# Layer 1 schedule: stagger of three steps between groups, statistics moved into per-position buffers, new look-ahead distances

A Trainium2 kernel in raw Bass, reviewed for correctness before it was run.

## The reference

~~~python
import numpy as np
import jax
import jax.numpy as jnp
def _softmax(x, axis=-1):
    return jax.nn.softmax(x, axis=axis)
def _gelu(x):
    return jax.nn.gelu(x, approximate=True)
def _silu(x):
    return jax.nn.silu(x)
def _sigmoid(x):
    return jax.nn.sigmoid(x)
def _layernorm(x, axis=-1, eps=1e-05):
    m = jnp.mean(x, axis=axis, keepdims=True)
    v = jnp.var(x, axis=axis, keepdims=True)
    return (x - m) / jnp.sqrt(v + eps)
def _scatter_add(tgt, idx, src, axis=0):
    return tgt.at[idx].add(src)
def _segment_sum(src, seg, n):
    return jax.ops.segment_sum(src, seg, n)
kernel_name = 'mk_adj_preln_d4_adj_r2_6878c0'
def setup_inputs(seed: int=0):
    np.random.seed(seed)
    _w = jnp.asarray
    def _rec_inputs():
        import jax
        import jax.numpy as jnp
        _gk = jax.random.key(seed)
        x = 7.22e-05 + 1 * jax.random.normal(jax.random.fold_in(_gk, 1), (128, 128, 128), jnp.float32)
        _a = jax.random.bernoulli(jax.random.fold_in(_gk, 2), 0.03125, (128, 128, 128))
        _a = jnp.logical_or(_a, jnp.swapaxes(_a, -1, -2))
        _a = jnp.logical_or(_a, jnp.eye(128, dtype=bool))
        _af = _a.astype(jnp.float32)
        _af = _af * jax.random.uniform(jax.random.fold_in(_gk, 3), (128, 128, 128), jnp.float32, 0.05, 1)
        adj = _af
        _nm = jnp.ones((128, 128), dtype=bool)
        nodemask = jnp.where(_nm, 1.0, 0.0).astype(jnp.float32)
        return (x, adj, nodemask)
    x, adj, nodemask = _rec_inputs()
    def _L0_gnn_setup():
        import jax, jax.numpy as jnp
        import numpy as np
        B, N, F_IN, F_OUT = (32, 512, 128, 128)
        EPS = 1e-08
        key = jax.random.key(seed)
        k1, k2, k3 = jax.random.split(key, 3)
        x = jax.random.normal(k1, (B, N, F_IN), dtype=jnp.float32)
        adj = jax.random.uniform(k2, (B, N, N), dtype=jnp.float32)
        fan_in, fan_out = (2 * F_IN, F_OUT)
        limit = float(np.sqrt(6.0 / (fan_in + fan_out)))
        weight = jax.random.uniform(k3, (2 * F_IN, F_OUT), minval=-limit, maxval=limit, dtype=jnp.float32)
        bias = jnp.zeros((F_OUT,), dtype=jnp.float32)
        return {'x': x, 'adj': adj, 'weight': weight, 'bias': bias}
    _L0_gnn_all = _L0_gnn_setup()
    _L0_gnn_in = {k: v for k, v in _L0_gnn_all.items() if k in ('weight', 'bias')}
    del _L0_gnn_all
    def _L1_gnn_setup():
        import jax, jax.numpy as jnp
        import numpy as np
        B, N, D, C, L = (64, 256, 128, 128, 5)
        EDGE_P = 0.02
        def _gru_cell(m, h, w_ih, w_hh, b_ih, b_hh):
            gi = m @ w_ih.T + b_ih
            gh = h @ w_hh.T + b_hh
            i_r, i_z, i_n = jnp.split(gi, 3, axis=-1)
            h_r, h_z, h_n = jnp.split(gh, 3, axis=-1)
            r = jax.nn.sigmoid(i_r + h_r)
            z = jax.nn.sigmoid(i_z + h_z)
            n = jnp.tanh(i_n + r * h_n)
            return (1.0 - z) * n + z * h
        key = jax.random.key(seed)
        ks = jax.random.split(key, 8)
        x = jax.random.normal(ks[0], (B, N, D), dtype=jnp.float32)
        adj = (jax.random.uniform(ks[1], (B, N, N)) < EDGE_P).astype(jnp.float32)
        mask = jnp.ones((B, N), dtype=jnp.float32)
        s = 1.0 / np.sqrt(C).astype(np.float32)
        weight = jax.random.uniform(ks[2], (L, C, C), minval=-s, maxval=s, dtype=jnp.float32)
        w_ih = jax.random.uniform(ks[3], (3 * C, C), minval=-s, maxval=s, dtype=jnp.float32)
        w_hh = jax.random.uniform(ks[4], (3 * C, C), minval=-s, maxval=s, dtype=jnp.float32)
        b_ih = jax.random.uniform(ks[5], (3 * C,), minval=-s, maxval=s, dtype=jnp.float32)
        b_hh = jax.random.uniform(ks[6], (3 * C,), minval=-s, maxval=s, dtype=jnp.float32)
        return dict(x=x, adj=adj, mask=mask, weight=weight, w_ih=w_ih, w_hh=w_hh, b_ih=b_ih, b_hh=b_hh)
    _L1_gnn_all = _L1_gnn_setup()
    _L1_gnn_in = {k: v for k, v in _L1_gnn_all.items() if k in ('weight', 'w_ih', 'w_hh', 'b_ih', 'b_hh')}
    del _L1_gnn_all
    def _L2_gnn_setup():
        import jax, jax.numpy as jnp
        import numpy as np
        LN_EPS = 1e-05
        key = jax.random.key(seed)
        k1, k2, k3, k4 = jax.random.split(key, 4)
        B, N, F, O = (8, 1024, 128, 128)
        x = jax.random.normal(k1, (B, N, F), dtype=jnp.float32)
        adj = jax.random.uniform(k2, (B, N, N), dtype=jnp.float32)
        gamma = jnp.ones((F,), jnp.float32)
        beta = jnp.zeros((F,), jnp.float32)
        W_self = jax.random.normal(k3, (F, O), dtype=jnp.float32) * (1.0 / np.sqrt(F))
        W_neigh = jax.random.normal(k4, (F, O), dtype=jnp.float32) * (1.0 / np.sqrt(F))
        return {'x': x, 'adj': adj, 'gamma': gamma, 'beta': beta, 'W_self': W_self, 'W_neigh': W_neigh}
    _L2_gnn_all = _L2_gnn_setup()
    _L2_gnn_in = {k: v for k, v in _L2_gnn_all.items() if k in ('gamma', 'beta', 'W_self', 'W_neigh')}
    del _L2_gnn_all
    def _L3_gnn_setup():
        import jax, jax.numpy as jnp
        import numpy as np
        D_IN = 128
        D_HID = 256
        key = jax.random.key(seed)
        k1, k2, k3, k4, k5, k6 = jax.random.split(key, 6)
        x = jax.random.normal(k1, (8, 2048, D_IN), dtype=jnp.float32)
        adj = jax.random.uniform(k2, (8, 2048, 2048), dtype=jnp.float32)
        s1 = 1.0 / np.sqrt(D_IN)
        s2 = 1.0 / np.sqrt(D_HID)
        W1 = jax.random.uniform(k3, (D_IN, D_HID), dtype=jnp.float32, minval=-s1, maxval=s1)
        b1 = jax.random.uniform(k4, (D_HID,), dtype=jnp.float32, minval=-s1, maxval=s1)
        W2 = jax.random.uniform(k5, (D_HID, D_IN), dtype=jnp.float32, minval=-s2, maxval=s2)
        b2 = jax.random.uniform(k6, (D_IN,), dtype=jnp.float32, minval=-s2, maxval=s2)
        eps = jnp.zeros((1,), dtype=jnp.float32)
        return {'x': x, 'adj': adj, 'eps': eps, 'W1': W1, 'b1': b1, 'W2': W2, 'b2': b2}
    _L3_gnn_all = _L3_gnn_setup()
    _L3_gnn_in = {k: v for k, v in _L3_gnn_all.items() if k in ('eps', 'W1', 'b1', 'W2', 'b2')}
    del _L3_gnn_all
    return {'x': x, 'adj': adj, 'nodemask': nodemask, 'L0_gnn_weight': _L0_gnn_in['weight'], 'L0_gnn_bias': _L0_gnn_in['bias'], 'L1_gnn_weight': _L1_gnn_in['weight'], 'L1_gnn_w_ih': _L1_gnn_in['w_ih'], 'L1_gnn_w_hh': _L1_gnn_in['w_hh'], 'L1_gnn_b_ih': _L1_gnn_in['b_ih'], 'L1_gnn_b_hh': _L1_gnn_in['b_hh'], 'L2_gnn_gamma': _L2_gnn_in['gamma'], 'L2_gnn_beta': _L2_gnn_in['beta'], 'L2_gnn_W_self': _L2_gnn_in['W_self'], 'L2_gnn_W_neigh': _L2_gnn_in['W_neigh'], 'L3_gnn_eps': _L3_gnn_in['eps'], 'L3_gnn_W1': _L3_gnn_in['W1'], 'L3_gnn_b1': _L3_gnn_in['b1'], 'L3_gnn_W2': _L3_gnn_in['W2'], 'L3_gnn_b2': _L3_gnn_in['b2']}
def reference(x, adj, nodemask, L0_gnn_weight, L0_gnn_bias, L1_gnn_weight, L1_gnn_w_ih, L1_gnn_w_hh, L1_gnn_b_ih, L1_gnn_b_hh, L2_gnn_gamma, L2_gnn_beta, L2_gnn_W_self, L2_gnn_W_neigh, L3_gnn_eps, L3_gnn_W1, L3_gnn_b1, L3_gnn_W2, L3_gnn_b2):
    import jax
    import jax.numpy as jnp
    def _L0_gnn_ref(x, adj, weight, bias):
        import jax, jax.numpy as jnp
        import numpy as np
        B, N, F_IN, F_OUT = (32, 512, 128, 128)
        EPS = 1e-08
        adj_norm = adj / (jnp.sum(adj, axis=-1, keepdims=True) + EPS)
        h_neigh = jnp.einsum('bnm,bmf->bnf', adj_norm, x)
        h_concat = jnp.concatenate([x, h_neigh], axis=-1)
        h = jnp.einsum('bnk,ko->bno', h_concat, weight) + bias
        return jax.nn.relu(h)
    def _L1_gnn_ref(x, adj, mask, weight, w_ih, w_hh, b_ih, b_hh):
        import jax, jax.numpy as jnp
        import numpy as np
        B, N, D, C, L = (64, 256, 128, 128, 5)
        EDGE_P = 0.02
        def _gru_cell(m, h, w_ih, w_hh, b_ih, b_hh):
            gi = m @ w_ih.T + b_ih
            gh = h @ w_hh.T + b_hh
            i_r, i_z, i_n = jnp.split(gi, 3, axis=-1)
            h_r, h_z, h_n = jnp.split(gh, 3, axis=-1)
            r = jax.nn.sigmoid(i_r + h_r)
            z = jax.nn.sigmoid(i_z + h_z)
            n = jnp.tanh(i_n + r * h_n)
            return (1.0 - z) * n + z * h
        A = (adj != 0).astype(x.dtype)
        h = x
        for l in range(weight.shape[0]):
            m = jnp.einsum('bnd,de->bne', h, weight[l])
            agg = jnp.einsum('bij,bid->bjd', A, m)
            h = _gru_cell(agg, h, w_ih, w_hh, b_ih, b_hh)
        return h * mask[..., None]
    def _L2_gnn_ref(x, adj, gamma, beta, W_self, W_neigh):
        import jax, jax.numpy as jnp
        import numpy as np
        LN_EPS = 1e-05
        mu = jnp.mean(x, axis=-1, keepdims=True)
        var = jnp.mean(jnp.square(x - mu), axis=-1, keepdims=True)
        xn = (x - mu) * jax.lax.rsqrt(var + LN_EPS) * gamma + beta
        d_out = jnp.sum(adj, axis=1)
        d_in = jnp.sum(adj, axis=2)
        s_out = jnp.where(d_out != 0, jax.lax.rsqrt(d_out), 0.0)
        s_in = jnp.where(d_in != 0, jax.lax.rsqrt(d_in), 0.0)
        A_norm = s_out[:, :, None] * adj * s_in[:, None, :]
        eye = jnp.eye(adj.shape[1], dtype=adj.dtype)
        L = eye[None, :, :] - A_norm
        neighbor = jnp.einsum('bij,bjf->bif', L, xn)
        pre = xn @ W_self + neighbor @ W_neigh
        return jax.nn.softplus(pre)
    def _L3_gnn_ref(x, adj, eps, W1, b1, W2, b2):
        import jax, jax.numpy as jnp
        import numpy as np
        D_IN = 128
        D_HID = 256
        aggregated = jnp.einsum('bnm,bmd->bnd', adj, x)
        h = (1.0 + eps) * x + aggregated
        h = jax.nn.relu(h @ W1 + b1)
        return h @ W2 + b2
    h = jnp.maximum(_layernorm(x, axis=-1), 0.0)
    x = x + _L0_gnn_ref(h, adj, L0_gnn_weight, L0_gnn_bias)
    h = jnp.maximum(_layernorm(x, axis=-1), 0.0)
    x = x + _L1_gnn_ref(h, adj, nodemask, L1_gnn_weight, L1_gnn_w_ih, L1_gnn_w_hh, L1_gnn_b_ih, L1_gnn_b_hh)
    h = jnp.maximum(_layernorm(x, axis=-1), 0.0)
    x = x + _L2_gnn_ref(h, adj, L2_gnn_gamma, L2_gnn_beta, L2_gnn_W_self, L2_gnn_W_neigh)
    h = jnp.maximum(_layernorm(x, axis=-1), 0.0)
    x = x + _L3_gnn_ref(h, adj, L3_gnn_eps, L3_gnn_W1, L3_gnn_b1, L3_gnn_W2, L3_gnn_b2)
    return x
_drawn_inputs = setup_inputs
def setup_inputs(seed=0):
    import zlib
    import numpy as np
    out = dict(_drawn_inputs(seed))
    spreads = {'L0_gnn_bias': (0.0, 0.1), 'L2_gnn_gamma': (1.0, 0.2), 'L2_gnn_beta': (0.0, 0.1)}
    factors = {'L3_gnn_b1': 6.214, 'L3_gnn_b2': 2.856}
    for name, (base, spread) in spreads.items():
        noise = np.random.default_rng([zlib.crc32(name.encode()), seed]).standard_normal(out[name].shape)
        drawn = base * np.exp(spread * noise) if base else spread * noise
        out[name] = jnp.asarray(drawn.astype(out[name].dtype))
    for name, factor in factors.items():
        out[name] = (out[name] * factor).astype(out[name].dtype)
    return out
~~~

## The kernel before

This version passed the check below.

Parts that the change does not touch are left out, as marked.

~~~python
from contextlib import ExitStack
import concourse.bass as bass
from concourse import mybir
from concourse.alu_op_type import AluOpType as ALU
F32 = mybir.dt.float32
F16 = mybir.dt.float16
I32 = mybir.dt.int32
ACT = mybir.ActivationFunctionType
AX = mybir.AxisListType.X
P = 128
GRAPHS = 128
GB = 4
RING = 4
NG = GRAPHS // GB
W = GB * P
LAYERS = 5
GATES = 3
LN_EPS = 1e-5
ROW_EPS = 1e-8
SH = 32.0
SW = 256.0
SLOTS = 4
QUAD = LAYERS * SLOTS
STAGGER = QUAD // SLOTS
EMPTY = sum(STAGGER * j // SLOTS for j in range(SLOTS))
SCRATCH = 7
RAW_AHEAD, MOMENTS_AHEAD, ROOT_AHEAD, CENTRE_AHEAD, ROWS_AHEAD = 9, 8, 7, 6, 5
NQ = NG // SLOTS
def after(eng, sem, value):
    if not (isinstance(value, int) and value <= 0):
        eng.wait_ge(sem, value)
def staggered(eng, stages, then=(), shift=0):
    def plain(part, t):
        for lag, stage in part:
            if 0 <= t - lag < NG:
                stage((t - lag) // RING, (t - lag) % RING)
    def head_of(part):
        head = max(lag for lag, _ in part) + RING
        return head + -head % RING
    def looped(part):
        head = head_of(part)
        with eng.Fori(0, (NG - head) // RING) as i:
            for u in range(RING):
                for lag, stage in part:
                    k = head + u - lag
                    stage(i + k // RING, k % RING)
    for t in range(head_of(stages)):
# ... lines 48 to 57 left out
def at_ticks(tasks):
    def stage(q, b):
        if isinstance(q, int) and RING * q + b in tasks:
            tasks[RING * q + b]()
    return 0, stage
def dma_count(q, b, back):
    return (b - back) % RING, 16 * (q + (b - back) // RING + 1)
def cols(tile, g, j=None):
    return tile[:, bass.ds(g * W, W)] if j is None else tile[:, bass.ds(g * W + j * P, P)]
def graphs(ap):
    return ap.rearrange("p (b d) -> p b d", b=GB)
def statistics(nc, dve, x_of, stats, stats_done, mv, moments_done, var, var_ready, nth):
    def raw():
        for j in range(GB):
            last = nc.vector.bn_stats(stats[:, j, :], x_of(j))
        last.then_inc(stats_done, 1)
    def moments():
        dve.wait_ge(stats_done, nth)
        nc.vector.nop(nofuse=True)
        for j in range(GB):
            last = nc.vector.bn_aggr(mv[:, j, :], stats[:, j, :])
        last.then_inc(moments_done, 1)
    def variance():
        dve.wait_ge(moments_done, nth)
        nc.vector.tensor_scalar(var, mv[:, :, 1], LN_EPS, None, ALU.add).then_inc(var_ready, 1)
    return raw, moments, variance
def per_node(ap):
    return ap.to_broadcast([P, GB, P])
def layer0(nc, c):
    x, adjT, pattern, sums = c["x"], c["adjT"], c["pattern"], c["sums"]
    with ExitStack() as ctx:
        sb = lambda name, shape, dt=F32: ctx.enter_context(nc.sbuf_tensor(name, shape, dt))
        sem = lambda name: ctx.enter_context(nc.semaphore(name))
        ring = lambda name, n, shape, dt=F32: [sb(f"l0_{name}{b}", shape, dt) for b in range(n)]
        ps = lambda name, shape: ctx.enter_context(nc.psum_tensor(name, shape, F32))
# ... lines 93 to 142 left out
        def _(sp):
# ... lines 144 to 163 left out
            def keep(q, b):
                g = RING * q + b
                sp.wait_ge(aT_done, g + 1)
                nc.sync.nop(nofuse=True)
                sp.dma_start(graphs(cols(adjT, g)), aT[b % 2][:]).then_inc(kept[b], 16)
            staggered(sp, [(5, keep), (0, load), at_ticks({0: load_weights, RING + 6: scratch_free})])
            for b in range(RING):
                sp.wait_ge(kept[b], 16 * NG // RING)
        @block.gpsimd
        def _(pool):
            def centre(q, b):
                g = RING * q + b
                pool.wait_ge(var_ready, g + 1)
                nc.gpsimd.tensor_tensor(rstd[b][:], var[b % 2][:], c["minus_half"][:], ALU.pow)\
                  .then_inc(rstd_ready, 1)
                after(pool, rows_turned, g - 3)
                nc.gpsimd.tensor_tensor(hn[b][:], graphs(cols(x, g)), per_node(mv[b % 2][:, :, 0:1]),
                                        ALU.subtract).then_inc(centred, 1)
            def add_bias(q, b):
                g = RING * q + b
                pool.wait_ge(own_done, g + 1)
                nc.gpsimd.tensor_tensor(pre[b % 2][:], pre[b % 2][:], bias[:], ALU.add).then_inc(biased, 1)
            def reduce_extremes():
                pool.wait_ge(extremes, 2)
                nc.gpsimd.partition_all_reduce(ext_all[:], ext[:], P,
                                               bass.bass_isa.ReduceOp.absmax).then_inc(spread, 1)
            nc.gpsimd.memset(c["ident"][:], 0.0).then_inc(ident0, 1)
            pool.wait_ge(ident0, 1)
            nc.gpsimd.affine_select(out=c["ident"][:], in_=c["ident"][:], compare_op=ALU.not_equal, fill=1.0,
# ... lines 193 to 196 left out
        def _(dve):
            def of(q, b):
                g = RING * q + b
                return statistics(nc, dve, lambda j: cols(x, g, j), stats[b % 2], stats_done, mv[b % 2],
                                  moments_done, var[b % 2][:], var_ready, g + 1)
            def raw(q, b):
                g = RING * q + b
                dve.wait_ge(x_loaded[b], dma_count(q, b, 0)[1])
# ... lines 205 to 239 left out
            def close(q, b):
                g = RING * q + b
                dve.wait_ge(gathered, g + 1)
                nc.vector.scalar_tensor_tensor(cols(x, g), pre[b % 2][:].rearrange("p b d -> p (b d)"), 0.0,
                                               cols(x, g), ALU.max, ALU.add).then_inc(x_done, 1)
            flat = wide.rearrange("p l e -> p (l e)")
            w_hi, w_lo = (c[n][:].rearrange("p l e -> p (l e)") for n in ("w_hi", "w_lo"))
# ... lines 247 to 275 left out
            def split_low():
                nc.vector.scalar_tensor_tensor(w_lo, flat, wscale[:], w_hi, ALU.mult, ALU.subtract)\
                  .then_inc(split_done, 1)
            nc.vector.memset(c["minus_half"][:], -0.5).then_inc(ones_set, 1)
            nc.vector.memset(c["ones"][:], 1.0).then_inc(ones_set, 1)
            for b in range(2):
# ... lines 282 to 289 left out
        def _(act):
            def scale(q, b):
                g = RING * q + b
                act.wait_ge(centred, g + 1)
                act.wait_ge(rstd_ready, g + 1)
                for j in range(GB):
                    last = nc.scalar.activation(hn[b][:, j, :], hn[b][:, j, :], ACT.Copy,
                                                scale=rstd[b][:, j:j + 1])
                last.then_inc(rows_ready, 1)
            def turned(q, b):
                g = RING * q + b
                act.wait_ge(rows_turned, g + 1)
# ... lines 302 to 318 left out
        def _(pe):
            def turn(q, b):
# ... lines 321 to 325 left out
                last.then_inc(adj_turned, 1)
                pe.wait_ge(rows_ready, g + 1)
                after(pe, hT_done, g)
                for j in range(GB):
# ... lines 330 to 362 left out
            pe.wait_ge(copied, LAYERS)
            staggered(pe, [(4, turn), (6, second), (4, columns), (5, first)])
def layer1(nc, c):
    x, pattern, w_hi, w_lo, sums, no_sum = (c[n] for n in "x pattern w_hi w_lo sums no_sum".split())
    R_, Z_, N_ = range(GATES)
    with ExitStack() as ctx:
        sb = lambda name, shape, dt=F32: ctx.enter_context(nc.sbuf_tensor(name, shape, dt))
        sem = lambda name: ctx.enter_context(nc.semaphore(name))
        ps = lambda name: ctx.enter_context(nc.psum_tensor(name, [P, W], F32))
        state = [sb(f"state{j}", [P, W]) for j in range(SLOTS)]
        state_hi = [sb(f"state_hi{j}", [P, W], F16) for j in range(SLOTS)]
        state_lo = [sb(f"state_lo{j}", [P, W], F16) for j in range(SLOTS)]
        node_hi = [sb(f"node_hi{b}", [P, W], F16) for b in range(2)]
        node_lo = [sb(f"node_lo{b}", [P, W], F16) for b in range(2)]
        agg_hi = [sb(f"agg_hi{b}", [P, W], F16) for b in range(2)]
        agg_lo = [sb(f"agg_lo{b}", [P, W], F16) for b in range(2)]
        cand = [sb(f"cand{b}", [P, W]) for b in range(2)]
        zgate = [sb(f"zgate{b}", [P, W]) for b in range(2)]
        diff = sb("diff", [P, W])
        rows = sb("rows", [P, W])
        stats = sb("l1_stats", [P, GB, 6])
        mv = sb("l1_mv", [P, GB, 2])
        var = sb("l1_var", [P, GB])
        rstd = sb("l1_rstd", [P, GB])
        psT = [ps(f"psT{b}") for b in range(2)]
        psQ = [ps(f"psQ{b}") for b in range(2)]
        psR, psZ, psI, psH = ps("psR"), ps("psZ"), ps("psI"), ps("psHn")
        (r_ready, z_ready, i_ready, h_ready, r_done, z_done, reset_done, pre_done, n_done, diff_done,
         gated, state_new) = (sem(n) for n in (
             "r_ready z_ready i_ready h_ready r_done z_done reset_done pre_done n_done diff_done "
             "gated state_new").split())
        (turned, node_hi_done, node_ready, agg_ready, agg_hi_done, agg_split, state_hi_done,
         state_ready) = (sem(n) for n in (
             "turned node_hi_done node_ready agg_ready agg_hi_done agg_split state_hi_done state_ready").split())
        (stats_done, moments_done, var_ready, rstd_ready, centred, rows_ready, out_turned, out_done) = (
            sem("l1_" + n) for n in (
                "stats_done moments_done var_ready rstd_ready centred rows_ready out_turned out_done").split())
        no_sum_done, sums_safe, roots_done = sem("no_sum_done"), sem("sums_safe"), sem("roots_done")
        block = ctx.enter_context(nc.Block())
        def place(q, k):
            slot = k % SLOTS
            since = k - STAGGER * slot
            group = SLOTS * (q + since // QUAD) + slot
            busy = not isinstance(group, int) or 0 <= group < NG
            return busy, since % QUAD < SLOTS, group, since % QUAD // SLOTS
        def steps_before(q, k):
            if isinstance(q, int):
                return sum(place(0, p)[0] for p in range(QUAD * q + k))
            return q * QUAD + (k - EMPTY)
        def quads(eng, step):
            for k in range(QUAD):
                step(0, k)
            with eng.Fori(1, NQ - 1) as q:
                for k in range(QUAD):
                    step(q, k)
            for k in range(QUAD + STAGGER * (SLOTS - 1) - 1):
                step(NQ - 1, k)
        def enters(q, k, by):
            busy, new, group, _ = place(q, k + by)
            return busy and new, group
        @block.tensor
        def _(pe):
            def gate(bank, gate_at, layer, hi, lo, start, stop):
                w_at = bass.ts(gate_at, P)
                nc.tensor.matmul(bank[:], w_hi[:, layer, w_at], hi, start=start, stop=False)
                nc.tensor.matmul(bank[:], w_hi[:, layer, w_at], lo, start=False, stop=False)
                return nc.tensor.matmul(bank[:], w_lo[:, layer, w_at], hi, start=False, stop=stop)
            def turn(bank, src):
                for j in range(GB):
                    last = nc.tensor.transpose(bank[:, bass.ts(j, P)], src[:, bass.ts(j, P)], c["ident"][:])
                return last
            def transposes(q, k):
                busy, new, group, _ = place(q, k)
                b = k % 2
                if new:
                    left = group - SLOTS
                    if not (isinstance(left, int) and left < 0):
                        pe.wait_ge(state_new, steps_before(q, k - SLOTS + 1))
                        pe.wait_ge(node_ready, steps_before(q, k - 1))
                        after(pe, out_done, left - 1)
                        turn(psT[b], state[k % SLOTS]).then_inc(out_turned, 1)
                    if busy:
                        pe.wait_ge(rows_ready, group + 1)
                        after(pe, node_ready, steps_before(q, k))
                        turn(psT[1 - b], rows).then_inc(turned, 1)
                elif busy:
                    pe.wait_ge(state_new, steps_before(q, k - SLOTS + 1))
                    after(pe, node_ready, steps_before(q, k - 1))
                    past = k % STAGGER
                    started = place(q, k - past)[2]
                    if past == 1 or isinstance(q, int):
                        pe.wait_ge(state_hi_done, steps_before(q, k - past + 1))
                    if past == 2 or isinstance(q, int):
                        after(pe, out_done, started - SLOTS + 1)
                    turn(psT[b], state[k % SLOTS]).then_inc(turned, 1)
            def aggregate(q, k):
                busy, _, group, _ = place(q, k)
                if not busy:
                    return
                b = k % 2
                pe.wait_ge(node_ready, steps_before(q, k + 1))
                after(pe, agg_split, steps_before(q, k - 1))
                for j in range(GB):
                    at = bass.ts(j, P)
                    nc.tensor.matmul(psQ[b][:, at], node_hi[b][:, at], cols(pattern, group, j),
                                     start=True, stop=False)
                    last = nc.tensor.matmul(psQ[b][:, at], node_lo[b][:, at], cols(pattern, group, j),
                                            start=False, stop=True)
                last.then_inc(agg_ready, 1)
            def step(q, k):
                busy, _, _, layer = place(q, k)
                slot, b = k % SLOTS, k % 2
                before, this = steps_before(q, k), steps_before(q, k + 1)
                hi, lo = state_hi[slot][:], state_lo[slot][:]
                if busy:
                    pe.wait_ge(state_ready, this)
# ... lines 479 to 497 left out
        def _(act):
            def node_high(q, k):
# ... lines 500 to 503 left out
                if new:
                    act.wait_ge(rows_ready, group + 1)
                else:
                    act.wait_ge(turned, steps_before(q, k + 1))
                after(act, agg_ready, steps_before(q, k - 1))
                nc.scalar.activation(node_hi[b][:], rows[:] if new else psT[b][:], ACT.Copy, scale=SH)\
                  .then_inc(node_hi_done, 1)
            def first_state(q, k):
                if enters(q, k, 0)[0]:
                    slot, b = k % SLOTS, k % 2
                    act.wait_ge(turned, steps_before(q, k + 1))
                    nc.scalar.activation(state[slot][:], psT[1 - b][:], ACT.Copy)
                    nc.scalar.activation(state_hi[slot][:], psT[1 - b][:], ACT.Copy, scale=SH)\
                      .then_inc(state_hi_done, 1)
            def aggregate_hi(q, k):
                if place(q, k)[0]:
                    b = k % 2
                    act.wait_ge(agg_ready, steps_before(q, k + 1))
                    after(act, z_ready, steps_before(q, k - 1))
                    nc.scalar.activation(agg_hi[b][:], psQ[b][:], ACT.Copy).then_inc(agg_hi_done, 1)
            def step(q, k):
                busy = place(q, k)[0]
                b = k % 2
                before, this = steps_before(q, k), steps_before(q, k + 1)
                node_high(q, k + 2)
                if busy:
                    act.wait_ge(r_ready, this)
                    after(act, state_new, steps_before(q, k - 1))
                    nc.scalar.activation(cand[b][:], psR[:], ACT.Sigmoid, bias=c["brz"][:, 0:1],
                                         scale=c["gscale"][:]).then_inc(r_done, 1)
                aggregate_hi(q, k + 1)
                if busy:
                    act.wait_ge(z_ready, this)
                    after(act, gated, steps_before(q, k - 1))
                    nc.scalar.activation(zgate[b][:], psZ[:], ACT.Sigmoid, bias=c["brz"][:, 1:2],
                                         scale=c["gscale"][:]).then_inc(z_done, 1)
                first_state(q, k + 2)
                busy3, new3, _, _ = place(q, k + 3)
                if busy3 and not new3:
                    act.wait_ge(state_new, before)
                    slot = (k - 1) % SLOTS
                    nc.scalar.activation(state_hi[slot][:], state[slot][:], ACT.Copy, scale=SH)\
                      .then_inc(state_hi_done, 1)
                if busy:
                    act.wait_ge(pre_done, this)
                    nc.scalar.activation(cand[b][:], cand[b][:], ACT.Tanh, bias=c["bin"][:],
                                         scale=c["gscale"][:]).then_inc(n_done, 1)
            nc.scalar.preload_act_table_set("sigmoid_and_others")
            node_high(0, 0)
            first_state(0, 0)
            aggregate_hi(0, 0)
            quads(act, step)
        @block.gpsimd
        def _(pool):
            def root(group):
                pool.wait_ge(var_ready, group + 1)
                after(pool, rows_ready, group)
                nc.gpsimd.tensor_tensor(rstd[:], var[:], c["minus_half"][:], ALU.pow).then_inc(rstd_ready, 1)
            def centre(q, k, group):
                last_start = steps_before(q, k - STAGGER + 1)
                after(pool, turned, last_start)
                after(pool, node_ready, last_start)
                nc.gpsimd.tensor_tensor(graphs(rows[:]), graphs(cols(x, group)), per_node(mv[:, :, 0:1]),
                                        ALU.subtract).then_inc(centred, 1)
            def root_of_sums(q, part):
                at = sums[:, bass.ds(q * 2 * GB * SLOTS + part * GB, GB)]
                nc.gpsimd.tensor_tensor(at, at, c["minus_half"][:], ALU.pow).then_inc(roots_done, 1)
            def step(q, k):
                busy = place(q, k)[0]
                slot, b = k % SLOTS, k % 2
                before, this = steps_before(q, k), steps_before(q, k + 1)
                if busy:
                    pool.wait_ge(n_done, this)
                    after(pool, state_new, before)
                    nc.gpsimd.tensor_tensor(diff[:], state[slot][:], cand[b][:], ALU.subtract)\
                      .then_inc(diff_done, 1)
                    pool.wait_ge(diff_done, this)
                    pool.wait_ge(z_done, this)
                    nc.gpsimd.tensor_tensor(diff[:], diff[:], zgate[b][:], ALU.mult).then_inc(gated, 1)
                if enters(q, k, ROOT_AHEAD)[0]:
                    root(enters(q, k, ROOT_AHEAD)[1])
                if enters(q, k, CENTRE_AHEAD)[0]:
                    centre(q, k + CENTRE_AHEAD, enters(q, k, CENTRE_AHEAD)[1])
                if k % STAGGER in (1, 2) and k < QUAD:
                    root_of_sums(q, 2 * (k // STAGGER) + k % STAGGER - 1)
            for j in range(2):
                root(j)
                centre(0, STAGGER * j, j)
            pool.wait_ge(sums_safe, 1)
            quads(pool, step)
            pool.wait_ge(roots_done, NQ * 2 * SLOTS)
        @block.vector
        def _(dve):
            def of(group):
                return statistics(nc, dve, lambda j: cols(x, group, j), stats, stats_done, mv,
                                  moments_done, var[:], var_ready, group + 1)
            def raw(group):
                after(dve, moments_done, group)
                of(group)[0]()
            def moments(group):
                after(dve, centred, group)
                raw_, moments_, variance_ = of(group)
                moments_()
                after(dve, rstd_ready, group)
                variance_()
            def make_rows(group):
                dve.wait_ge(centred, group + 1)
                dve.wait_ge(rstd_ready, group + 1)
                for j in range(GB):
                    last = nc.vector.tensor_scalar(rows[:, bass.ts(j, P)], rows[:, bass.ts(j, P)],
                                                   rstd[:, j:j + 1], 0.0, ALU.mult, ALU.max)
                last.then_inc(rows_ready, 1)
            def node_low(q, k):
                busy, new, _, _ = place(q, k)
                if busy:
                    b = k % 2
                    dve.wait_ge(node_hi_done, steps_before(q, k + 1))
                    nc.vector.scalar_tensor_tensor(node_lo[b][:], rows[:] if new else psT[b][:], SH, node_hi[b][:],
                                                   ALU.mult, ALU.subtract).then_inc(node_ready, 1)
            def state_low(q, k):
                slot = k % SLOTS
                dve.wait_ge(state_hi_done, steps_before(q, k + 1))
                nc.vector.scalar_tensor_tensor(state_lo[slot][:], state[slot][:], SH, state_hi[slot][:],
                                               ALU.mult, ALU.subtract).then_inc(state_ready, 1)
            def aggregate_low(q, k):
                if place(q, k)[0]:
                    b = k % 2
                    dve.wait_ge(agg_hi_done, steps_before(q, k + 1))
                    nc.vector.tensor_tensor(agg_lo[b][:], psQ[b][:], agg_hi[b][:], ALU.subtract)\
                       .then_inc(agg_split, 1)
            def leave(group, b):
                dve.wait_ge(out_turned, group + 1)
                for j in range(GB):
                    last = nc.vector.scalar_tensor_tensor(
                        cols(x, group, j), psT[b][:, bass.ts(j, P)],
                        c["mask"][:, bass.ds(group * GB + j, 1)], cols(x, group, j), ALU.mult, ALU.add)
                last.then_inc(out_done, 1)
            def update(q, k):
                if place(q, k)[0]:
                    dve.wait_ge(gated, steps_before(q, k + 1))
                    nc.vector.tensor_tensor(state[k % SLOTS][:], cand[k % 2][:], diff[:], ALU.add)\
                      .then_inc(state_new, 1)
            def step(q, k):
                busy = place(q, k)[0]
                b = k % 2
                this = steps_before(q, k + 1)
                node_low(q, k + 2)
                if busy:
                    dve.wait_ge(r_done, this)
                    dve.wait_ge(h_ready, this)
                    nc.vector.scalar_tensor_tensor(cand[b][:], psH[:], c["bhn"][:], cand[b][:], ALU.add, ALU.mult)\
                      .then_inc(reset_done, 1)
                aggregate_low(q, k + 1)
                update(q, k - 1)
                if busy:
                    dve.wait_ge(reset_done, this)
                    dve.wait_ge(i_ready, this)
                    nc.vector.tensor_tensor(cand[b][:], cand[b][:], psI[:], ALU.add).then_inc(pre_done, 1)
                _, new2, group2, _ = place(q, k + 2)
                if enters(q, k, 2)[0]:
                    state_low(q, k + 2)
                busy3, new3, _, _ = place(q, k + 3)
                if busy3 and not new3:
                    state_low(q, k + 3)
                if new2 and not (isinstance(group2, int) and group2 < SLOTS):
                    leave(group2 - SLOTS, b)
                for by, prepare_group in ((RAW_AHEAD, raw), (MOMENTS_AHEAD, moments), (ROWS_AHEAD, make_rows)):
                    if enters(q, k, by)[0]:
                        prepare_group(enters(q, k, by)[1])
            nc.vector.tensor_scalar(no_sum[:], sums[:], 0.0, None, ALU.is_equal).then_inc(no_sum_done, 1)
            raw(0)
            moments(0)
            dve.wait_ge(no_sum_done, 1)
            nc.vector.tensor_tensor(sums[:], sums[:], no_sum[:], ALU.add).then_inc(sums_safe, 1)
            make_rows(0)
            raw(1)
            moments(1)
            node_low(0, 0)
            state_low(0, 0)
            aggregate_low(0, 0)
            quads(dve, step)
            dve.wait_ge(out_done, NG)
def layers_2_and_3(nc, c):
    HID = 2
    SHIFT = 2
    x, adjT, sums = c["x"], c["adjT"], c["sums"]
    with ExitStack() as ctx:
        sb = lambda name, shape, dt=F32: ctx.enter_context(nc.sbuf_tensor(name, shape, dt))
        sem = lambda name: ctx.enter_context(nc.semaphore(name))
        ring = lambda name, n, shape, dt=F32: [sb(f"l2_{name}{b}", shape, dt) for b in range(n)]
        ps = lambda name, shape: ctx.enter_context(nc.psum_tensor(name, shape, F32))
        wcat = sb("l2_wcat", [P, 2, P])
        gb = sb("l2_gb", [P, 2])
        has_sum = sb("l2_has_sum", [P, NG * 2 * GB])
        rows = ring("rows", RING, [P, GB, P])
        xn = ring("xn", RING, [P, GB, P])
        aS_u = sb("aS_u", [P, 2, 2, W])
        aS, u = ([aS_u[:, t, b].rearrange("p (b d) -> p b d", b=GB) for b in range(2)] for t in range(2))
        hid = [aS_u[:, b] for b in range(2)]
        xnT = ring("xnT", 2, [P, GB, P])
        own = ring("own", RING, [P, GB, P])
        pre = ring("pre", RING, [P, GB, P])
        soft = ring("soft", RING, [P, GB, P])
        stats = ring("stats", 2, [P, GB, 6])
        mv = ring("mv", 2, [P, GB, 2])
        inner = ring("inner", 2, [P, GB])
        stats2 = ring("stats2", 2, [P, GB, 6])
# ... lines 711 to 715 left out
        ps2 = [ps(f"l2_ps2{b}", [P, GB, P]) for b in range(2)]
        (w_loaded, w_link, w_ready, stats_done, moments_done, inner_ready, rows_ready,
         stats2_done, moments2_done, var2_ready, rstd2_ready, centred, xn_ready, aS_ready, xn_turned, xnT_done,
         first_done, u_done, own_done, second_done, pre_done, abs_done, exp_done, log_done, soft_done,
         x_done) = (
            sem("l2_" + n) for n in (
                "w_loaded w_link w_ready stats_done moments_done inner_ready rows_ready "
                "stats2_done moments2_done var2_ready rstd2_ready centred xn_ready aS_ready xn_turned xnT_done "
                "first_done u_done own_done second_done pre_done abs_done exp_done log_done soft_done "
                "x_done").split())
# ... lines 726 to 767 left out
        def _(pool):
            def root2(q, b):
                g = RING * q + b
                pool.wait_ge(var2_ready, g + 1)
                nc.gpsimd.tensor_tensor(rstd2[b][:], var2[b % 2][:], c["minus_half"][:], ALU.pow)\
                  .then_inc(rstd2_ready, 1)
            def centre(q, b):
                g = RING * q + b
                pool.wait_ge(moments2_done, g + 1)
                after(pool, xn_turned, g - 3)
                nc.gpsimd.tensor_tensor(xn[b][:], rows[b][:], per_node(mv2[b][:, :, 0:1]), ALU.subtract)\
                  .then_inc(centred, 1)
            def scale_adj(q, b):
                g = RING * q + b
# ... lines 782 to 795 left out
            def loops(q, b):
                g = RING * q + b
                if isinstance(q, int) and q == 0:
                    pool.wait_ge(loop_ready, GB)
                    pool.wait_ge(centred, NG)
                    pool.wait_ge(stats2_done, NG)
                after(pool, mixed, g - 3)
                nc.gpsimd.tensor_tensor(aI[b][:], graphs(cols(adjT, g)), self_loop[:], ALU.add)\
                  .then_inc(aI_ready, 1)
            def add_b2(q, b):
                g = RING * q + b
                pool.wait_ge(summed, g + 1)
                nc.gpsimd.tensor_tensor(out[b][:], out[b][:], b2[:], ALU.add).then_inc(out_ready, 1)
            pool.wait_ge(w_ready, 1)
            staggered(pool, [(10, add), (2, centre), (2, root2), (5, scale_adj)],
                      [(7, add_b2), (0, root3), (1, loops)], SHIFT)
        @block.vector
        def _(dve):
            def raw(q, b):
                g = RING * q + b
                after(dve, moments_done, g - 1)
                for j in range(GB):
                    last = nc.vector.bn_stats(stats[b % 2][:, j, :], cols(x, g, j))
                last.then_inc(stats_done, 1)
            def moments(q, b):
                g = RING * q + b
                after(dve, rows_ready, g - 1)
                after(dve, inner_ready, g - 1)
                dve.wait_ge(stats_done, g + 1)
                nc.vector.nop(nofuse=True)
                for j in range(GB):
                    last = nc.vector.bn_aggr(mv[b % 2][:, j, :], stats[b % 2][:, j, :])
                last.then_inc(moments_done, 1)
            def clip(q, b):
                g = RING * q + b
                dve.wait_ge(moments_done, g + 1)
                after(dve, centred, g - 3)
                for j in range(GB):
                    last = nc.vector.tensor_scalar(rows[b][:, j, :], cols(x, g, j), mv[b % 2][:, j, 0:1], 0.0,
                                                   ALU.subtract, ALU.max)
                last.then_inc(rows_ready, 1)
                after(dve, var2_ready, g - 1)
                nc.vector.tensor_scalar(inner[b % 2][:], mv[b % 2][:, :, 1], LN_EPS, LN_EPS ** 2,
                                        ALU.mult, ALU.add).then_inc(inner_ready, 1)
            def raw2(q, b):
                g = RING * q + b
                dve.wait_ge(rows_ready, g + 1)
                for j in range(GB):
                    last = nc.vector.bn_stats(stats2[b % 2][:, j, :], rows[b][:, j, :])
# ... lines 845 to 868 left out
            def finish(q, b):
# ... lines 870 to 872 left out
                nc.vector.scalar_tensor_tensor(flat(soft[b]), flat(pre[b]), 0.0, flat(soft[b]),
                                               ALU.max, ALU.add).then_inc(soft_done, 1)
            def of_x3(q, b):
                g = RING * q + b
# ... lines 877 to 890 left out
            def clip3(q, b):
                dve.wait_ge(normed, RING * q + b + 1)
                nc.vector.tensor_scalar(rows3[b][:], rows3[b][:], 0.0, None, ALU.max).then_inc(rows3_ready, 1)
            def finish3(q, b):
                g = RING * q + b
# ... lines 896 to 902 left out
            def self_loops():
                dve.wait_ge(w3_loaded, 5 * 16)
                nc.vector.tensor_scalar(eps1[:], eps1[:], 1.0, None, ALU.add).then_inc(eps_ready, 1)
                dve.wait_ge(eps_ready, 1)
                for j in range(GB):
# ... lines 908 to 910 left out
            nc.vector.tensor_tensor(wcat[:, 0, :], wcat[:, 0, :], wcat[:, 1, :], ALU.add)
            nc.vector.tensor_scalar(has_sum[:], c["no_sum"][:], -1.0, 1.0, ALU.mult, ALU.add).then_inc(w_link, 1)
            dve.wait_ge(w_link, 1)
            nc.vector.tensor_tensor(sums[:], sums[:], has_sum[:], ALU.mult).then_inc(w_link, 1)
            dve.wait_ge(w_link, 2)
            outer_part = sums[:].rearrange("p (g t j) -> p g t j", t=2, j=GB)[:, :, 1, :]
            nc.vector.tensor_scalar(outer_part, outer_part, -1.0, None, ALU.mult).then_inc(w_ready, 1)
            dve.wait_ge(w_ready, 1)
            staggered(dve, [(9, finish), (1, clip), (7, outer), (1, raw2), (0, raw), (1, moments2),
# ... lines 920 to 923 left out
        def _(act):
            def scale(q, b):
                g = RING * q + b
                act.wait_ge(centred, g + 1)
                act.wait_ge(rstd2_ready, g + 1)
                for j in range(GB):
                    last = nc.scalar.activation(xn[b][:, j, :], xn[b][:, j, :], ACT.Copy,
                                                scale=rstd2[b][:, j:j + 1])
                last.then_inc(xn_ready, 1)
            def turned(q, b):
                g = RING * q + b
                act.wait_ge(xn_turned, g + 1)
# ... lines 936 to 1039 left out
def gnn_stack_kernel(nc, c):
    with ExitStack() as ctx:
        sb = lambda name, shape, dt=F32: ctx.enter_context(nc.sbuf_tensor(name, shape, dt))
# ... lines 1043 to 1054 left out
        with ExitStack() as until_layer2:
            early = lambda name, shape: until_layer2.enter_context(nc.sbuf_tensor(name, shape, F16))
# ... lines 1057 to 1062 left out
def kernel(**inputs):
# ... lines 1064 to 1068 left out
    spread = lambda v: np.ascontiguousarray(np.broadcast_to(np.tile(v, GB), (P, W)))
# ... lines 1070 to 1083 left out
    c = {n: nc.dram_tensor(n, v.shape, mybir.dt.from_np(v.dtype), kind="ExternalInput").ap()
         for n, v in arrays.items()}
    c["out"] = nc.dram_tensor("out", (GRAPHS, P, P), F32, kind="ExternalOutput").ap()
# ... lines 1087 to 1090 left out
~~~

## The change

The recurrent layer runs four groups of graphs interleaved over a quad of 20 steps. The change starts a new group every 3 steps instead of every 5, so fewer steps run with empty slots at the start and end. Group statistics are computed together late in the previous quad and kept in `mv`, `var` and `rstd` with one plane per group position. Only centring and row scaling of the single `rows` buffer stay tied to each group's entry, at shorter look-ahead distances.

~~~diff
--- before.py
+++ after.py
@@ -20,10 +20,11 @@
 SH = 32.0
 SW = 256.0
 SLOTS = 4
 QUAD = LAYERS * SLOTS
-STAGGER = QUAD // SLOTS
+STAGGER = 3
 EMPTY = sum(STAGGER * j // SLOTS for j in range(SLOTS))
+CENTRE_AHEAD, ROWS_AHEAD, STATS_FROM = 4, 3, 10
 SCRATCH = 7
 RAW_AHEAD, MOMENTS_AHEAD, ROOT_AHEAD, CENTRE_AHEAD, ROWS_AHEAD = 9, 8, 7, 6, 5
 NQ = NG // SLOTS
 def after(eng, sem, value):
@@ -380,11 +381,11 @@
         zgate = [sb(f"zgate{b}", [P, W]) for b in range(2)]
         diff = sb("diff", [P, W])
         rows = sb("rows", [P, W])
         stats = sb("l1_stats", [P, GB, 6])
-        mv = sb("l1_mv", [P, GB, 2])
-        var = sb("l1_var", [P, GB])
-        rstd = sb("l1_rstd", [P, GB])
+        mv = sb("l1_mv", [P, SLOTS, GB, 2])
+        var = sb("l1_var", [P, SLOTS, GB])
+        rstd = sb("l1_rstd", [P, SLOTS, GB])
         psT = [ps(f"psT{b}") for b in range(2)]
         psQ = [ps(f"psQ{b}") for b in range(2)]
         psR, psZ, psI, psH = ps("psR"), ps("psZ"), ps("psI"), ps("psHn")
         (r_ready, z_ready, i_ready, h_ready, r_done, z_done, reset_done, pre_done, n_done, diff_done,
@@ -399,11 +400,11 @@
                 "stats_done moments_done var_ready rstd_ready centred rows_ready out_turned out_done").split())
         no_sum_done, sums_safe, roots_done = sem("no_sum_done"), sem("sums_safe"), sem("roots_done")
         block = ctx.enter_context(nc.Block())
         def place(q, k):
-            slot = k % SLOTS
-            since = k - STAGGER * slot
-            group = SLOTS * (q + since // QUAD) + slot
+            nth = k * STAGGER % SLOTS
+            since = k - STAGGER * nth
+            group = SLOTS * (q + since // QUAD) + nth
             busy = not isinstance(group, int) or 0 <= group < NG
             return busy, since % QUAD < SLOTS, group, since % QUAD // SLOTS
         def steps_before(q, k):
             if isinstance(q, int):
@@ -419,8 +420,16 @@
                 step(NQ - 1, k)
         def enters(q, k, by):
             busy, new, group, _ = place(q, k + by)
             return busy and new, group
+        def last_start(q, k):
+            past = next(p for p in range(1, QUAD) if place(q, k - p)[1])
+            return past, place(q, k - past)[2]
+        def statistics_at(q, k, later):
+            nth, odd = divmod(k - later - STATS_FROM, 2)
+            if odd or not 0 <= nth < SLOTS or (isinstance(q, int) and q >= NQ - 1):
+                return None
+            return SLOTS * (q + 1) + nth, nth
         @block.tensor
         def _(pe):
             def gate(bank, gate_at, layer, hi, lo, start, stop):
                 w_at = bass.ts(gate_at, P)
@@ -447,10 +456,9 @@
                         turn(psT[1 - b], rows).then_inc(turned, 1)
                 elif busy:
                     pe.wait_ge(state_new, steps_before(q, k - SLOTS + 1))
                     after(pe, node_ready, steps_before(q, k - 1))
-                    past = k % STAGGER
-                    started = place(q, k - past)[2]
+                    past, started = last_start(q, k)
                     if past == 1 or isinstance(q, int):
                         pe.wait_ge(state_hi_done, steps_before(q, k - past + 1))
                     if past == 2 or isinstance(q, int):
                         after(pe, out_done, started - SLOTS + 1)
@@ -554,17 +562,21 @@
             aggregate_hi(0, 0)
             quads(act, step)
         @block.gpsimd
         def _(pool):
-            def root(group):
+            def root(group, nth):
                 pool.wait_ge(var_ready, group + 1)
-                after(pool, rows_ready, group)
-                nc.gpsimd.tensor_tensor(rstd[:], var[:], c["minus_half"][:], ALU.pow).then_inc(rstd_ready, 1)
+                after(pool, rows_ready, group - SLOTS + 1)
+                nc.gpsimd.tensor_tensor(rstd[:, nth, :], var[:, nth, :], c["minus_half"][:], ALU.pow)\
+                  .then_inc(rstd_ready, 1)
             def centre(q, k, group):
-                last_start = steps_before(q, k - STAGGER + 1)
-                after(pool, turned, last_start)
-                after(pool, node_ready, last_start)
-                nc.gpsimd.tensor_tensor(graphs(rows[:]), graphs(cols(x, group)), per_node(mv[:, :, 0:1]),
+                nth = k * STAGGER % SLOTS
+                if not (isinstance(group, int) and group == 0):
+                    entered = steps_before(q, k - last_start(q, k)[0] + 1)
+                    pool.wait_ge(turned, entered)
+                    pool.wait_ge(node_ready, entered)
+                pool.wait_ge(moments_done, group + 1)
+                nc.gpsimd.tensor_tensor(graphs(rows[:]), graphs(cols(x, group)), per_node(mv[:, nth, :, 0:1]),
                                         ALU.subtract).then_inc(centred, 1)
             def root_of_sums(q, part):
                 at = sums[:, bass.ds(q * 2 * GB * SLOTS + part * GB, GB)]
                 nc.gpsimd.tensor_tensor(at, at, c["minus_half"][:], ALU.pow).then_inc(roots_done, 1)
@@ -579,40 +591,43 @@
                       .then_inc(diff_done, 1)
                     pool.wait_ge(diff_done, this)
                     pool.wait_ge(z_done, this)
                     nc.gpsimd.tensor_tensor(diff[:], diff[:], zgate[b][:], ALU.mult).then_inc(gated, 1)
-                if enters(q, k, ROOT_AHEAD)[0]:
-                    root(enters(q, k, ROOT_AHEAD)[1])
+                if statistics_at(q, k, 2):
+                    root(*statistics_at(q, k, 2))
                 if enters(q, k, CENTRE_AHEAD)[0]:
                     centre(q, k + CENTRE_AHEAD, enters(q, k, CENTRE_AHEAD)[1])
-                if k % STAGGER in (1, 2) and k < QUAD:
-                    root_of_sums(q, 2 * (k // STAGGER) + k % STAGGER - 1)
-            for j in range(2):
-                root(j)
-                centre(0, STAGGER * j, j)
+                if k in sum_places:
+                    root_of_sums(q, sum_places.index(k))
+            sum_places = (1, 3, 4, 6, 7, 8, 9, 10)
+            root(0, 0)
+            centre(0, 0, 0)
+            for nth in range(1, SLOTS):
+                root(nth, nth)
+            centre(0, STAGGER, 1)
             pool.wait_ge(sums_safe, 1)
             quads(pool, step)
             pool.wait_ge(roots_done, NQ * 2 * SLOTS)
         @block.vector
         def _(dve):
-            def of(group):
-                return statistics(nc, dve, lambda j: cols(x, group, j), stats, stats_done, mv,
-                                  moments_done, var[:], var_ready, group + 1)
-            def raw(group):
+            def of(group, nth):
+                return statistics(nc, dve, lambda j: cols(x, group, j), stats, stats_done, mv[:, nth],
+                                  moments_done, var[:, nth, :], var_ready, group + 1)
+            def raw(group, nth):
                 after(dve, moments_done, group)
-                of(group)[0]()
-            def moments(group):
-                after(dve, centred, group)
-                raw_, moments_, variance_ = of(group)
+                of(group, nth)[0]()
+            def moments(group, nth):
+                after(dve, centred, group - SLOTS + 1)
+                _, moments_, variance_ = of(group, nth)
                 moments_()
-                after(dve, rstd_ready, group)
+                after(dve, rstd_ready, group - SLOTS + 1)
                 variance_()
-            def make_rows(group):
+            def make_rows(group, nth):
                 dve.wait_ge(centred, group + 1)
                 dve.wait_ge(rstd_ready, group + 1)
                 for j in range(GB):
                     last = nc.vector.tensor_scalar(rows[:, bass.ts(j, P)], rows[:, bass.ts(j, P)],
-                                                   rstd[:, j:j + 1], 0.0, ALU.mult, ALU.max)
+                                                   rstd[:, nth, j:j + 1], 0.0, ALU.mult, ALU.max)
                 last.then_inc(rows_ready, 1)
             def node_low(q, k):
                 busy, new, _, _ = place(q, k)
                 if busy:
@@ -666,22 +681,27 @@
                 if busy3 and not new3:
                     state_low(q, k + 3)
                 if new2 and not (isinstance(group2, int) and group2 < SLOTS):
                     leave(group2 - SLOTS, b)
-                for by, prepare_group in ((RAW_AHEAD, raw), (MOMENTS_AHEAD, moments), (ROWS_AHEAD, make_rows)):
-                    if enters(q, k, by)[0]:
-                        prepare_group(enters(q, k, by)[1])
+                if statistics_at(q, k, 0):
+                    raw(*statistics_at(q, k, 0))
+                if statistics_at(q, k, 1):
+                    moments(*statistics_at(q, k, 1))
+                starts, started = enters(q, k, ROWS_AHEAD)
+                if starts:
+                    make_rows(started, (k + ROWS_AHEAD) * STAGGER % SLOTS)
             nc.vector.tensor_scalar(no_sum[:], sums[:], 0.0, None, ALU.is_equal).then_inc(no_sum_done, 1)
-            raw(0)
-            moments(0)
+            raw(0, 0)
+            moments(0, 0)
             dve.wait_ge(no_sum_done, 1)
             nc.vector.tensor_tensor(sums[:], sums[:], no_sum[:], ALU.add).then_inc(sums_safe, 1)
-            make_rows(0)
-            raw(1)
-            moments(1)
+            make_rows(0, 0)
             node_low(0, 0)
             state_low(0, 0)
             aggregate_low(0, 0)
+            for nth in range(1, SLOTS):
+                raw(nth, nth)
+                moments(nth, nth)
             quads(dve, step)
             dve.wait_ge(out_done, NG)
 def layers_2_and_3(nc, c):
     HID = 2
~~~

## The check

The check is the build for the chip, then a run in the instruction-level simulator with its race detector on. The run must end, and the outputs must be finite and agree with the reference within bounds. The ways it can end:

A. it passes
B. a data race: two accesses to the same memory (SBUF, PSUM or DRAM) that nothing orders, a PSUM bank conflict among them
C. a semaphore race: a wait that different increments can meet, or an increment or clear that is not ordered with a wait and can change what the wait sees
D. deadlock or hang: instructions wait on each other for ever, whether the build finds the cycle, the simulator stops, or the run times out
E. NaN or inf turns up in an output or on the way
F. wrong values: finite, but they differ from the reference by more than the check allows
G. a read of memory that was never written or still holds another tile's data, or an access out of bounds
H. the build refuses the kernel: no space, an operand or instruction that the hardware rules do not allow, or a check of the builder such as low-precision accumulation
I. the chip stops the program with an error

## The review, before the run

**Constants (least trusted place).** The change adds `CENTRE_AHEAD, ROWS_AHEAD, STATS_FROM = 4, 3, 10`. Two lines below, the old `RAW_AHEAD, MOMENTS_AHEAD, ROOT_AHEAD, CENTRE_AHEAD, ROWS_AHEAD = 9, 8, 7, 6, 5` still stands. The later assignment wins, so the code runs with `CENTRE_AHEAD = 6`, `ROWS_AHEAD = 5` and `STATS_FROM = 10`.

**Counts of centre and make_rows.** In quad 0, groups 0 to 3 enter at k = 0, 3, 6, 9.
- `centre`: the prologue does groups 0 and 1. The loop with distance 6 does group 2 at k=0 and group 3 at k=3. None is lost.
- `make_rows`: the prologue now does only group 0. With distance 3, group 1 would come at k=0. With distance 5 it would need k=-2, which does not exist. The first call in the loop is at k=1, where `enters(0, 1, 5)` gives group 2. Group 1 never gets `make_rows`.

**Trace of the waits.** `rows_ready` stands at 1 after the prologue.
- PE, turning step 3 (group 1), runs `pe.wait_ge(rows_ready, group + 1)`, which needs 2.
- ACT at step 1 calls `node_high(0, 3)`. It is new, so `act.wait_ge(rows_ready, group + 1)` also needs 2.
- DVE at step 1 starts with `node_low(0, 3)`, which waits for `node_hi_done` ≥ `steps_before(0, 4)` = 2. ACT cannot supply that. DVE therefore does not even reach `make_rows(2)` at the end of that step.
- If DVE did reach it, `dve.wait_ge(centred, 3)` needs Pool's `centre` of group 2. At step 0 Pool waits for `turned` ≥ 2 and `node_ready` ≥ 2, the same events of group 1.

All four engines wait on each other, and no other instruction increments `rows_ready`. Nothing between the prologue and this point depends on data, so the stop is certain if these constants hold.

**Pool waiting ahead.** With distance 6 and stagger 3, `centre` at step k waits for the turn of step k+3 where the group before enters 3 steps earlier. PE, ACT and DVE do that around step k+1. Pool's `gated` for step k comes before the wait, so this alone would stall but not lock.

**Checked and found safe.**
- `place`: `nth = k * 3 % 4` makes `since` a multiple of 4. A state slot k%4 belongs to one group at a time, and `since % QUAD < SLOTS` holds only at an entry.
- `EMPTY` = 0+0+1+2 = 3 matches the empty places k = 1, 2, 5.
- The tail of 20+9-1 = 28 steps reaches k=27, where `new2` at k=29 lets the last group leave.
- `stats`: `after(dve, moments_done, group)` orders its reuse.
- `mv`, `var`, `rstd` planes: reuse four groups later is ordered by `centred`, `rstd_ready` and `rows_ready` at `group - SLOTS + 1`.
- Prologue `rows`: `centre(0, STAGGER, 1)` waits for `turned` and `node_ready` of step 0, so group 0's readers have finished.
- `sum_places` has eight entries per quad, so `roots_done` reaches `NQ * 2 * SLOTS`.
- PSUM use is unchanged: psT, psQ and four gate banks make eight banks of 2 KiB. The bank parity b = k%2 does not depend on the stagger.
- SBUF grows by only 192 bytes per partition (`mv` 32 to 128, `var` and `rstd` 16 to 64 each). The layer is close to full, so a small risk remains.
- Operand shapes are unchanged: `[P, GB]` for the roots and `[P, GB, 1]` broadcast for the mean.

**Numerics.** The arithmetic is the same. Had group 1 not blocked, its rows would have stayed unscaled and unclipped, but the semaphore count stops the run first.

Chances: A 3%, B 2%, C 1%, D 90%, E 0%, F 1%, G 1%, H 2%, I 0%.

Forecast: D.

## The result

The version deadlocked.

~~~text
DeadlockException: Deadlock detected!
simulate(): machine quiescent with 9 timeline(s) still parked — deadlock:
  core 0 I-2212: parked on SemWait { wait: SyncWait { sync_type: semaphore, id: 171, ant_name: Some("l1_rows_ready"), wait_mode: sem_ge_imm, wait_value: Some(2), wait_reg: None }, receive_overhead_ns: 12 }
  core 0 I-4985: parked on SemWait { wait: SyncWait { sync_type: semaphore, id: 171, ant_name: Some("l1_rows_ready"), wait_mode: sem_ge_imm, wait_value: Some(2), wait_reg: None }, receive_overhead_ns: 4 }
  core 0 I-6032: parked on SemWait { wait: SyncWait { sync_type: semaphore, id: 158, ant_name: Some("turned"), wait_mode: sem_ge_imm, wait_value: Some(2), wait_reg: None }, receive_overhead_ns: 8 }
  core 0 I-6701: parked on SemWait { wait: SyncWait { sync_type: semaphore, id: 159, ant_name: Some("node_hi_done"), wait_mode: sem_ge_imm, wait_value: Some(2), wait_reg: None }, receive_overhead_ns: 7 }
  core 0 I-6703: parked on DeviceAcquire { device: Engine { engine: DVE, component: WAIT_STAGE }, role: OTHER, parts: DeviceParts { mask: 65535, mode: 0 } }
  core 0 I-6705: parked on DeviceAcquire { device: Engine { engine: DVE, component: WAIT_STAGE }, role: OTHER, parts: DeviceParts { mask: 65535, mode: 0 } }
  core 0 I-6707: parked on DeviceAcquire { device: Engine { engine: DVE, component: WAIT_STAGE }, role: OTHER, parts: DeviceParts { mask: 65535, mode: 0 } }
  core 0 I-6709: parked on DeviceAcquire { device: Engine { engine: DVE, component: WAIT_STAGE }, role: OTHER, parts: DeviceParts { mask: 65535, mode: 0 } }
  core 0 I-8155: parked on SemWait { wait: SyncWait { sync_type: semaphore, id: 97, ant_name: Some("barrier_Pool_Activation_PE_DVE_SP_release"), wait_mode: sem_ge_imm, wait_value: Some(1), wait_reg: None }, receive_overhead_ns: 0 }
  Core 0: DVE waits for ACT, ACT waits for DVE.
  The program has branches, so an instruction said to be still to come may never run.
  Core 0: DVE is stuck at I-6701 (TensorScalarPtr, kernel.py:636): node_hi_done (Sem159) is 1 and must be >= 2. ACT I-4986 (Activation, kernel.py:517) would add 1, but comes 1 instruction after I-4985, where ACT is stuck; 58 more instructions would add to it.
  Core 0: ACT is stuck at I-4985 (EventSemaphore, just before kernel.py:517): l1_rows_ready (Sem171) is 1 and must be >= 2. DVE I-6713 (TensorScalarPtr, kernel.py:628) would add 1, but comes 8 instructions after I-6701, where DVE is stuck; 9 more instructions would add to it.
[cut]
~~~

## The repair

A later version passed the same check. Against the failing version:

~~~diff
--- before.py
+++ after.py
@@ -19,19 +19,18 @@
 ROW_EPS = 1e-8
 SH = 32.0
 SW = 256.0
 SLOTS = 4
 QUAD = LAYERS * SLOTS
 STAGGER = 3
 EMPTY = sum(STAGGER * j // SLOTS for j in range(SLOTS))
 CENTRE_AHEAD, ROWS_AHEAD, STATS_FROM = 4, 3, 10
 SCRATCH = 7
-RAW_AHEAD, MOMENTS_AHEAD, ROOT_AHEAD, CENTRE_AHEAD, ROWS_AHEAD = 9, 8, 7, 6, 5
 NQ = NG // SLOTS
 def after(eng, sem, value):
     if not (isinstance(value, int) and value <= 0):
         eng.wait_ge(sem, value)
 def staggered(eng, stages, then=(), shift=0):
     def plain(part, t):
         for lag, stage in part:
             if 0 <= t - lag < NG:
                 stage((t - lag) // RING, (t - lag) % RING)
~~~

## Why

**The lines.** The change adds `CENTRE_AHEAD, ROWS_AHEAD, STATS_FROM = 4, 3, 10`. Two lines below, it keeps `RAW_AHEAD, MOMENTS_AHEAD, ROOT_AHEAD, CENTRE_AHEAD, ROWS_AHEAD = 9, 8, 7, 6, 5`. Python binds the last assignment, so the functions see `CENTRE_AHEAD` 6 and `ROWS_AHEAD` 5.

**The lost trip.** With `STAGGER = 3`, groups 0 to 3 enter at k = 0, 3, 6 and 9. The DVE prologue calls only `make_rows(0, 0)`. The loop calls `make_rows` when `enters(q, k, ROWS_AHEAD)` holds. For group 1 and distance 5 that would be k = -2, which no trip has. The first call in the loop is at k = 1, and it is for group 2.

Counting the calls gives 1 in the prologue. Quad 0 gives 4 (k = 1, 4, 15, 18). The six trips of the Fori give 24, and the last quad gives 2 (k = 1, 4). That is 31 for 32 groups. The code after the prologue holds 4 + 4 + 2 = 10 such instructions, which matches the tool: I-6713 and "9 more instructions would add to it".

**How it stops.** After the prologue `rows_ready` is 1.
- ACT, at the head of step 1, runs `node_high(0, 3)`. Group 1 is new, so it waits for `rows_ready` ≥ 2. This is I-4985, and its activation I-4986 stands right behind it.
- DVE, at the head of step 1, runs `node_low(0, 3)`. It waits for `node_hi_done` ≥ `steps_before(0, 4)`, which is 2 because places 1 and 2 are empty. This is I-6701, and it needs I-4986.
- The next `rows_ready` increment on DVE, I-6713, comes 8 instructions later. These are the update, two `state_low`, one separate wait and four row scalings of step 1. So I-6713 belongs to group 2.
- Pool, at step 0, runs `centre` for group 2 and waits for `turned` ≥ 2. This is I-6032.
- The other wait for `rows_ready` ≥ 2, I-2212, fits PE's `transposes` for group 1. Pool's first `root` in the loop needs only 1.

The tool prints a DVE–ACT cycle. The cause beneath it is a missing increment. I-6713 would lift the count to 2 for the wrong group. It would itself wait for `centred` ≥ 3, which Pool cannot give while it waits for `turned`.

**The repair.** It deletes the old assignment, so 4 and 3 take effect. With distance 3, `make_rows` runs at k = 0, 3, 6 and 17 for groups 1 to 4. The count becomes 1 + 4 + 24 + 3 = 32. DVE scales group 1 at the end of step 0, before its `node_low(0, 3)` at step 1. The increment that ACT and PE need now precedes the wait that needs ACT. This is a cure: each group gets its row scaling, and the version passed.

The deletion also changes `CENTRE_AHEAD` from 6 to 4. The number of `centre` calls is 32 either way, so that half is not what supplies the missing increment. `RAW_AHEAD`, `MOMENTS_AHEAD` and `ROOT_AHEAD` have no user left in layer 1, and their removal has no effect on the stop.

**Not settled.** No run keeps `CENTRE_AHEAD` at 6 with `ROWS_AHEAD` at 3, so whether the centring distance alone would be harmless is not run.

## On a chip

A chip would hang too: the instruction streams hold no `rows_ready` increment for group 1, and ACT, DVE and PE would stay at their waits until the execute times out. This rests on the code and on the Trainium skill's page "Debugging Trainium Hangs", which names unsatisfiable semaphore waits as a cause of kernel hangs.

## The review in hindsight

The review was right in cause and letter. The deciding step was to read the constants as Python binds them, "The later assignment wins", and then to look for the trip that serves group 1: "With distance 5 it would need k=-2, which does not exist." Its predicted waits (ACT `rows_ready` 2, DVE `node_hi_done` 2, Pool `turned` 2) are the parked ones.

One wording is too broad, and one remark is untested. The words "no other instruction increments `rows_ready`" are too broad: ten later `make_rows` instructions do, by the tool's count (I-6713 and 9 more). They are unreachable, and the first belongs to group 2. The review had said as much about group 2 a few lines earlier.

The remark that Pool waiting ahead "would stall but not lock" was reasoned only around step k+1. No run tests it, since the repair moves both distances.

## What to carry to other kernels

When a change re-tunes look-ahead distances held in module constants, check that each name is assigned once, and read the value that the functions will see. For each look-ahead producer, list the groups that the prologue serves and the first trip of the loop that serves the next one. Then compare the total of its increments with the number of groups. A deadlock report that names a cycle may hide a missing increment: check whether the instruction said to add belongs to the trip that waits.
